# A change to a kernel

A Trainium2 kernel in raw Bass for eight cores. Each change is traced through the code before it is run; then its result is given, and at the end why.

## The inputs

From the reference program:

~~~python
kernel_name = 'mk_sandwich_d2_jaxref_r8_2bdd86'
~~~

The reference program's inputs, by name, type and shape, before any split over the cores:

~~~text
L0_attn_x: float32 [8, 512, 128]
L0_attn_Wq: float32 [128, 128]
L0_attn_gq: float32 [128]
L0_attn_bq: float32 [128]
L0_attn_Wk: float32 [128, 128]
L0_attn_gk: float32 [128]
L0_attn_bk: float32 [128]
L0_attn_Wv: float32 [128, 128]
L0_attn_gv: float32 [128]
L0_attn_bv: float32 [128]
L0_attn_Wp: float32 [128, 128]
L0_attn_bp: float32 [128]
L0_ffn_gate_w: float32 [16, 128]
L0_ffn_w1: float32 [16, 64, 128]
L0_ffn_w2: float32 [16, 128, 64]
L0_ffn_sfc1: float32 [256, 128]
L0_ffn_sfc2: float32 [256, 128]
L0_ffn_sfc3: float32 [128, 256]
L1_attn_W_Q: float32 [128, 128]
L1_attn_W_K: float32 [128, 128]
L1_attn_W_V: float32 [128, 128]
L1_attn_W_K_prime: float32 [128, 128]
L1_attn_W_O: float32 [128, 128]
L1_attn_alpha: float32 []
L1_ffn_wqkv: float32 [2, 128, 1536]
L1_ffn_q_scale: float32 [2, 64]
L1_ffn_k_scale: float32 [2, 64]
L1_ffn_wo: float32 [2, 512, 128]
L1_ffn_ln_g: float32 [2, 128]
L1_ffn_ln_b: float32 [2, 128]
L1_ffn_w1: float32 [2, 128, 682]
L1_ffn_b1: float32 [2, 682]
L1_ffn_w2: float32 [2, 341, 128]
L1_ffn_b2: float32 [2, 128]
~~~

## The kernel

This version passes the check below. Parts that the changes do not touch are left out, as marked.

~~~python
from contextlib import ExitStack
import numpy as np
import concourse.bass as bass
from concourse import mybir
ALU = mybir.AluOpType
ACT = mybir.ActivationFunctionType
AX = mybir.AxisListType
F32 = mybir.dt.float32
F32R = mybir.dt.float32r
BF16 = mybir.dt.bfloat16
U32 = mybir.dt.uint32
P = 128
B, N, D = 8, 512, 128
T = N // P
# ... lines 15 to 20 left out
EXPERTS, HID_E, SHARED = 16, 64, 256
UNITS = SHARED // P + EXPERTS * HID_E // P
HEADS, HD = 16, 8
G = HEADS // 4
LAYERS, LH, LD = 2, 8, 64
# ... lines 26 to 30 left out
def build(nc, x, wl0, gb, bp, gate, ew_a, ew_u, ew_d, wl1, alpha, wqkv, qks, wo, lngb, fw1, fb1, fw2, fb2,
          c_mat, c_sel, c_band, c_small, c_rot, c_place, out):
    ctx = ExitStack()
    with ctx:
# ... lines 35 to 38 left out
        ps = ctx.enter_context(nc.psum_tensor("ps", [P, 8, 512], F32))
        arena = ctx.enter_context(nc.sbuf_tensor("arena", [P, 8192], F32))
        arena2 = ctx.enter_context(nc.sbuf_tensor("arena2", [P, TILES * (D + 1)], F32))
# ... lines 42 to 50 left out
        bp_sb = sb("bp_sb", [P, D])
        gate_sb = sb("gate_sb", [P, EXPERTS])
        wa_sb = sb("wa_sb", [P, UNITS, P])
        wu_sb = sb("wu_sb", [P, 2, P])
        wd_sb = sb("wd_sb", [P, UNITS, D])
        w1_sb = sb("w1_sb", [P, 5, D])
# ... lines 57 to 68 left out
        ident, shift, carry, blocks = (mats[:, i, :] for i in range(4))
# ... lines 70 to 95 left out
        sig = part(2048, 3, N, arena=arena2)
        x_in = sb("x_in", [P, T, D])
        xa = sb("xa", [P, T, D])
        xb = sb("xb", [P, T, D])
        xc = xa
        o_rows = sb("o_rows", [P, T, D])
        xn = sb("xn", [P, T, D])
        xT = sb("xT", [P, N])
        hT = sb("hT", [P, N])
        y = x_in
        ln_st = sb("ln_st", [P, T, 6])
        ln_mv = sb("ln_mv", [P, T, 2])
        ln_ve = sb("ln_ve", [P, T])
        ln_rs = sb("ln_rs", [P, T])
# ... lines 110 to 123 left out
        act_h = sb("act_h", [P, 2, N])
        hid = sb("hid", [P, 2, N])
        cov = hid[:, 1, 0:D + 1]
        vv, vvw = hid[:, 0, 0:D], hid[:, 0, D:2 * D]
# ... lines 128 to 138 left out
        att = o_rows
# ... lines 140 to 151 left out
        rows_of = (y, o_rows, y)
# ... lines 153 to 164 left out
        s_w = {use: signal(f"s_w_{use}") for use in ("norm", "moe", "staged", "heads", "local")}
# ... lines 166 to 172 left out
        p_var = signal("p_var")
# ... lines 174 to 186 left out
        n_aff = signal("n_aff")
        s_var = signal("s_var")
        s_rstd = signal("s_rstd")
        s_rows = signal("s_rows")
        s_turned = signal("s_turned")
        s_cols = signal("s_cols")
        s_vone = signal("s_vone")
        a_var = signal("a_var")
        a_rstd = signal("a_rstd")
        a_rows = signal("a_rows")
# ... lines 197 to 204 left out
        s_oput = signal("s_oput")
# ... lines 206 to 212 left out
        s_silu = signal("s_silu")
        s_hid = signal("s_hid")
        s_down = signal("s_down")
# ... lines 216 to 225 left out
        s_amax = signal("s_amax")
# ... lines 227 to 235 left out
        s_lout = signal("s_lout")
        l_qkv = signal("l_qkv")
        l_sq = signal("l_sq")
# ... lines 239 to 271 left out
        LOADS = {
            "norm": [(gb_sb[:], gb), (bp_sb[:], bp)],
            "moe": [(gate_sb[:], gate), (sel_f, c_sel), (wa_sb[:], ew_a), (wu_sb[:], ew_u), (wd_sb[:], ew_d)],
            "staged": [(band_f, c_band), (rot_in, c_rot), (qks_sb[:], qks), (place_in, c_place),
                       (alpha_sb[:, 0:1], alpha)],
            "heads": [(w1_sb[:], wl1)],
# ... lines 278 to 281 left out
        LOADED = {use: 16 * len(loads) for use, loads in LOADS.items()}
# ... lines 283 to 291 left out
        KINDS = (1, 0, 2)
        TERMS = ((0, 0, 1), (0, 1, 0), (0, 1, 0))
# ... lines 294 to 302 left out
        HALF_AT = dict(turn_rows=(-20, -4), shift=(16, 43), turn_normed=(25, 51), up0=(26, 54), up1=(30, 56),
                       up2=(32, 57), down0=(36, 59), down1=(44, 63), down2=(45, 63),
                       copy_rows=(-21, 1), copy_normed=(27, 49), gelu0=(30, 57), gelu1=(39, 60), gelu2=(43, 62),
                       moments=(18, 36), normed=(20, 44), hid0=(26, 53), hid1=(28, 54), hid2=(35, 56),
                       bias=(34, 51), rows=(37, 62), last_moments=(52, 63), last_normed=(52, 66), last_added=(57, 79),
                       rstd=(18, 38), last_rstd=(61, 79))
# ... lines 309 to 330 left out
        def tiles_before(k):
            return T * (k - 1) if k <= 2 else 2 * T + 2 * (k - 3)
# ... lines 333 to 335 left out
        def _(sp):
            def store_out():
                for h in range(2):
                    half = slice(2 * h, 2 * h + 2)
                    sp.wait_ge(s_final, h + 1)
                    sp.dma_start(out_rows[:, half, :], xc[:, half, :]).then_inc(s_out, 16)
            sp.dma_start(x_in[:, :, :], x[:, 0:T, :]).then_inc(p_own, 16)
# ... lines 343 to 345 left out
            for use, loads in LOADS.items():
                for dst, src in loads:
                    sp.dma_start(dst, src).then_inc(s_w[use], 16)
            def spread(g, kind):
                dst = q_max[:, g, :] if kind == 0 else kk[:, g, kind - 1, :]
                for r in range(3):
                    src = (near, left)[TERMS[kind][r]]
                    sp.dma_start(dst[r:P:4, :].bitcast(F32), src[32 * g:32 * g + 32, kind, :].bitcast(F32))\
# ... lines 354 to 370 left out
        def _(pool):
# ... lines 372 to 375 left out
            pool.wait_ge(p_var, 1)
            pool.tensor_tensor(ln_rs[:, :], ln_ve[:, :], half_neg[:, 0:T], ALU.pow).then_inc(p_rstd, 1)
            for c in range(CHUNKS):
                r = slice(c * CHUNK, (c + 1) * CHUNK)
                pool.wait_ge(p_var, c + 2)
                pool.tensor_tensor(r_rs[:, r], r_ve[:, r], half_neg[:, 0:CHUNK], ALU.pow)
                pool.drain()
                pool.tensor_tensor(r_nm[:, r], r_mv[:, r, 0], r_rs[:, r], ALU.mult)
                pool.drain()
                pool.tensor_scalar(r_nm[:, r], r_nm[:, r], -1.0, None, ALU.mult).then_inc(p_rstd, 1)
            pool.wait_ge(n_var, 1)
# ... lines 387 to 392 stand in the diff
                pool.wait_ge(a_var, k)
                pool.tensor_tensor((ln_rs, ln_rs2)[k - 1][:, :], ln_ve[:, :], half_neg[:, 0:T], ALU.pow).then_inc(a_rstd, 1)
            pool.wait_ge(s_w["staged"], LOADED["staged"])
            pool.wait_ge(s_disp, 1)
            pool.memset(mx[:, :, :, :].bitcast(F32), 0.0)
            pool.tensor_copy(ident_r[:, :], ident)
            pool.tensor_copy(place[:, :, :], place_in[:, :, :])
            pool.memset(q_max[:, :, :].bitcast(F32), 0.0)
            for a in range(2):
                pool.tensor_copy(kk[:, :, a, :], k_ones[:, a:a + 1].unsqueeze(2).to_broadcast([P, G, N]))
            pool.drain()
# ... lines 404 to 406 left out
            pool.tensor_scalar(alpha_sb[:, 1:2], alpha_sb[:, 0:1], -1.0, 1.0, ALU.mult, ALU.add)
            pool.drain().then_inc(c_heads, 1)
            def rstd(k, m=T):
                dst = ln_rs2 if k in (2, 4) else ln_rs
                pool.wait_ge(s_var, k)
                pool.tensor_tensor(dst[:, 0:m], ln_ve[:, 0:m], half_neg[:, 0:m], ALU.pow).then_inc(s_rstd, 1)
            pool.tensor_tensor(v_aug[:, :, :, :].rearrange("p t h c -> p (t h) c"),
                               one_at_hd.unsqueeze(1).to_broadcast([P, T * HEADS, 32]),
                               zero.unsqueeze(2).to_broadcast([P, T * HEADS, 32]), ALU.add).then_inc(s_vone, 1)
            pool.memset(kT[:, :, 64:P], 0.0)
# ... lines 417 to 422 stand in the diff
                for i in range(2):
                    sc = qks_sb[:, l, i, :].unsqueeze(1).to_broadcast([P, T, LD])
                    pool.tensor_tensor(rot[:, l, 2 * i, :, :], rot_in[:, 2 * i, :, :], sc, ALU.mult)
                    for a in range(2):
                        pool.tensor_tensor(rot[:, l, 2 * i + 1, :, a * H:(a + 1) * H],
                                           rot_in[:, 2 * i + 1, :, a * H:(a + 1) * H],
                                           qks_sb[:, l, i, (1 - a) * H:(2 - a) * H].unsqueeze(1)
                                           .to_broadcast([P, T, H]), ALU.mult)
            pool.drain().then_inc(c_local, 1)
            for g in range(G - 1):
                pool.wait_ge(s_onrm, 2 * g + 2)
                first, second = (o_nrm[:, i, :, :].rearrange("p (t j) d -> p t (j d)", t=T) for i in range(2))
                pool.tensor_tensor(att[:, :, 32 * g:32 * g + 32], first, second, ALU.add).then_inc(s_att, 1)
            rstd(3)
            rstd(4)
# ... lines 438 to 441 left out
            def q_rows(l, t):
# ... lines 443 to 446 left out
                pool.tensor_tensor(qk_rows[:, 0, :], rq[:, 0, :], rq[:, 1, :], ALU.add).then_inc(l_qrow, 1)
            def norm_probs(l, t, e):
                pool.wait_ge(l_r, half_no(l, t, e))
                pool.tensor_tensor(l_p[:, e:LH:2, :], l_p[:, e:LH:2, :],
                                   l_rec[:, e:LH:2].unsqueeze(2).to_broadcast([P, PAIRS, P]), ALU.mult)\
                    .then_inc(l_pn, 1)
            for l, n in timetable():
# ... lines 454 to 468 left out
                h = half_at(n, "rstd")
                if h is not None:
                    rstd(half_norm_no(l, h), 2)
                h = half_at(n, "last_rstd")
                if h is not None and l == LAYERS - 1:
                    rstd(last_norm_no(h), 2)
        @block.scalar
        def _(act):
            act.dma_start(small[:], c_small).then_inc(s_small, 16)
            for dst, src in FIRST_LOADS:
                act.dma_start(dst, src).then_inc(s_w0, 16)
# ... lines 480 to 482 left out
            act.copy(xT[:, :], ps[:, 0, :]).then_inc(p_cols, 1)
# ... lines 484 to 491 left out
            act.wait_ge(n_aff, 1)
            for i in (2, 0, 1):
                act.activation(sig[:, i, :], ps[:, 1 + i, :], ACT.Sigmoid,
# ... lines 495 to 498 left out
            act.copy(vvw[:, :], ps[:, 4, P:2 * P]).then_inc(s_vvw, 1)
            def columns(k, dst):
                act.wait_ge(s_turned, k)
                act.copy(dst, ps[:, 0, :]).then_inc(s_cols, 1)
            act.wait_ge(a_turned, 2)
            act.copy(xT[:, :], ps[:, 0, :]).then_inc(a_cols, 1)
# ... lines 505 to 507 left out
            for n in range(UNITS):
# ... lines 509 to 512 left out
                if n >= 2:
                    act.wait_ge(s_hid, n - 1)
                act.activation(act_h[:, n % 2, :], ps[:, 1 + n % 2, :], ACT.Silu).then_inc(s_silu, 1)
            columns(1, xT[:, :])
# ... lines 517 to 538 left out
            def placed(i):
                act.wait_ge(s_placed, i + 1)
                dst = (kk[:, 0, 0, :], q_max[:, 0, :])[i]
                act.activation(dst, ps[:, (2, 6)[i], :], ACT.Identity, bias=(k_ones[:, 0:1], 0.0)[i]).then_inc(s_first, 1)
# ... lines 543 to 562 left out
            columns(2, xT[:, :])
            act.wait_ge(s_zero, 1)
            act.wait_ge(s_w["local"], LOADED["local"])
            def columns_late(l, h):
                act.wait_ge(s_turned, turn_no(l, 0, h))
# ... lines 568 to 571 left out
            def normed_columns(l, h):
                act.wait_ge(s_turned, turn_no(l, 1, h))
                act.activation(xT[:, H2 * h:H2 * h + H2], ps[:, sum_bank[h], 0:H2], ACT.Identity,
                               bias=lngb_sb[:, l, 1:2], scale=lngb_sb[:, l, 0:1]).then_inc(s_cols, 1)
            def gelu(l, h, c):
# ... lines 577 to 580 left out
                act.activation(act_h[0:m, i % 2, 0:H2], ps[0:m, up_bank[h] + c % 2, 0:H2], ACT.Gelu,
                               bias=fb1_sb[0:m, l, 1, c:c + 1]).then_inc(f_act, 1)
            def squares(l, t, c):
# ... lines 584 to 586 left out
                act.wait_ge(l_qkv, 3 * (i - 1) + (2, 1)[c])
                act.activation(sq[:, c, :], ps[:, c, :], ACT.Square).then_inc(l_sq, 1)
            def values(l, t):
                i = l * T + t + 1
                act.wait_ge(l_qkv, 3 * i)
# ... lines 592 to 653 left out
                if t is not None:
                    turned_probs(l, t, 1)
                h = half_at(n, "copy_normed")
                if h is not None:
                    normed_columns(l, h)
                for c in range(len(FF)):
                    h = half_at(n, f"gelu{c}")
                    if h is not None:
                        gelu(l, h, c)
                        if c == len(FF) - 1 and h == 1 and l + 1 < LAYERS:
                            act.activation(scratch[:, :], zero, ACT.Exp)
# ... lines 665 to 672 stand in the diff
                    dve.bn_aggr(ln_mv[:, t, :], ln_st[:, t, :])
                dve.drain()
                dve.tensor_scalar(ln_ve[:, :], ln_mv[:, :, 1], EPS, None, ALU.add).then_inc(var, 1)
            def normed(src, dst, rows=None):
                for t in range(T):
                    tile = dve.tensor_scalar(dst[:, t, :], src[:, t, :], ln_mv[:, t, 0:1], ln_rs2[:, t:t + 1],
                                             ALU.subtract, ALU.mult)
# ... lines 680 to 687 stand in the diff
                dve.drain()
                dve.tensor_scalar(ln_cov[:, :], ln_cov[:, :], 2.0 / D, None, ALU.mult)
                dve.drain()
                dve.wait_ge(rstd, k)
                dve.scalar_tensor_tensor(ln_ve[:, :], ln_rs[:, :], -EPS, ln_cov[:, :], ALU.mult, ALU.add)
                dve.drain()
                dve.tensor_tensor(ln_ve[:, :], ln_ve[:, :], ln_rs[:, :], ALU.mult)
                dve.drain()
                dve.tensor_tensor(ln_ve[:, :], ln_ve[:, :], x_vk[:, :], ALU.add).then_inc(var, 1)
                for t in range(T):
                    dve.scalar_tensor_tensor(shifted[:, t, :], src[:, t, :], ln_rs[:, t:t + 1], x_old[:, t, :],
                                             ALU.mult, ALU.add)
                dve.tensor_tensor(ln_nm[:, :], ln_mv[:, :, 0], ln_rs[:, :], ALU.mult)
                dve.drain()
                dve.tensor_tensor(ln_mv[:, :, 0], ln_nm[:, :], x_mu[:, :], ALU.add)
                dve.drain()
                dve.wait_ge(rstd, k + 1)
                normed(shifted, dst, rows)
                for t in range(T):
                    dve.tensor_scalar(x_new[:, t, :], shifted[:, t, :], ln_nm[:, t:t + 1], None, ALU.subtract)
                dve.tensor_scalar(x_vk[:, :], ln_ve[:, :], 1.0, None, ALU.add)
                dve.drain()
            dve.wait_ge(p_own, 16)
            moments(x_in, p_var)
            dve.drain()
            dve.tensor_scalar(x_vk[:, :], ln_ve[:, :], 1.0, None, ALU.add)
            dve.tensor_copy(x_mu[:, :], ln_mv[:, :, 0])
            def rest_stats(c):
                r = slice(c * CHUNK, (c + 1) * CHUNK)
                dve.wait_ge(p_rest[c], 16)
                for t in range(c * CHUNK, (c + 1) * CHUNK):
                    dve.bn_stats(r_st[:, t, :], x_rest[:, t, :])
                dve.drain()
                for t in range(c * CHUNK, (c + 1) * CHUNK):
                    dve.bn_aggr(r_mv[:, t, :], r_st[:, t, :])
                dve.drain()
                dve.tensor_scalar(r_ve[:, r], r_mv[:, r, 1], EPS, None, ALU.add).then_inc(p_var, 1)
            dve.wait_ge(p_rstd, 1)
            for t in range(T):
                dve.tensor_scalar(xn_all[:, t, 0:D], x_in[:, t, :], ln_mv[:, t, 0:1], ln_rs[:, t:t + 1],
                                  ALU.subtract, ALU.mult).then_inc(p_rows, 1)
# ... lines 729 to 731 left out
            for t in range((CHUNKS - 1) * CHUNK, REST):
                dve.tensor_scalar(xn_all[:, T + t, 0:D], x_rest[:, t, :], r_rs[:, t:t + 1], r_nm[:, t:t + 1],
                                  ALU.mult, ALU.add).then_inc(p_last, 1)
            dve.wait_ge(s_w["norm"], LOADED["norm"])
            dve.tensor_scalar(bn[:, 4, :], gb_sb[:, 1:6:2], 4.0, -4.0, ALU.mult, ALU.add)
            dve.wait_ge(p_wcov, 1)
            dve.tensor_tensor(wcov[:, :, :], ps[:, 5, 0:3 * D].rearrange("p (i d) -> p i d", i=3), w0[:, 0:3, :],
                              ALU.mult).then_inc(p_prod, 1)
            dve.tensor_copy(h_mean[:, :], ps[:, 6, 0:3])
            dve.drain()
            dve.tensor_tensor(h_sq[:, :], h_mean[:, :], h_mean[:, :], ALU.mult)
            dve.drain()
            dve.wait_ge(p_diag, 1)
            dve.tensor_tensor(bn[:, 0, :], ps[:, 7, 0:3], h_sq[:, :], ALU.subtract)
            dve.drain()
            dve.tensor_scalar(bn[:, 0, :], bn[:, 0, :], 0.0, EPS, ALU.max, ALU.add).then_inc(n_var, 1)
            dve.wait_ge(n_rstd, 1)
            dve.scalar_tensor_tensor(bn[:, 2, :], bn[:, 1, :], 4.0, gb_sb[:, 0:6:2], ALU.mult, ALU.mult)
            dve.drain()
            dve.tensor_tensor(bn[:, 0, :], bn[:, 2, :], h_mean[:, :], ALU.mult)
            dve.drain()
            dve.tensor_tensor(bn[:, 3, :], bn[:, 4, :], bn[:, 0, :], ALU.subtract).then_inc(n_aff, 1)
            dve.wait_ge(s_vvps, 1)
# ... lines 755 to 765 stand in the diff
            dve.tensor_copy(logit[:, :, :], ps[:, 6, 0:T * EXPERTS].rearrange("p (t e) -> p t e", t=T))
            dve.drain()
            for t in range(T):
                dve.max(top_v[:, t, :], logit[:, t, :])
            dve.drain()
            dve.tensor_tensor(top_d[:, :], top_v[:, :, 1], top_v[:, :, 0], ALU.subtract).then_inc(s_top, 1)
            for t in range(T):
                dve.max_index(top_i[:, t, :], top_v[:, t, :], logit[:, t, :])
            dve.drain()
            dve.tensor_copy(top_if[:, :, :], top_i[:, :, 0:2])
            dve.drain()
            iota_b = iota.unsqueeze(1).to_broadcast([P, T, EXPERTS])
            for i in range(2):
                dve.tensor_tensor(disp[:, i, :, :], iota_b,
# ... lines 780 to 785 stand in the diff
            dve.drain()
            dve.tensor_tensor(disp[:, 0, :, :], disp[:, 2, :, :], disp[:, 3, :, :], ALU.add)
# ... lines 788 to 793 stand in the diff
            dve.tensor_copy(disp_p[:, :, E:2 * E], disp[:, 1, :, :])
# ... lines 795 to 808 stand in the diff
                    .then_inc(s_left, 1)
            def maxima(n):
                s, qt, j = n // 16, n // 4 % 4, n % 4
                if s >= 2 and n % 16 == 0:
                    dve.wait_ge(s_mps, s - 1)
                dve.wait_ge(s_aps, n + 1)
                c = 32 * j + 3 + 4 * (s % 2)
                dve.tensor_reduce(mx[:, s % 2, qt, c:c + 1], ps[:, 3 + n % 3, :], AX.X, ALU.max,
                                  negate=True).then_inc(s_amax, 1)
            def output(s):
                g, a = divmod(s, 2)
# ... lines 820 to 825 left out
                dve.scalar_tensor_tensor(o_nrm[:, a, :, :], o[:, :, 0:HD], alpha_sb[:, a:a + 1],
                                         rec[:, :].unsqueeze(2).to_broadcast([P, T * 4, HD]), ALU.mult, ALU.mult)\
                    .then_inc(s_onrm, 1)
                if a == 1 and g == G - 1:
                    dve.drain()
                    first, second = (o_nrm[:, i, :, :].rearrange("p (t j) d -> p t (j d)", t=T) for i in range(2))
                    dve.tensor_tensor(att[:, :, 32 * g:32 * g + 32], first, second, ALU.add)
            dve.wait_ge(c_heads, 1)
            remainder(KINDS[0])
            remainder(KINDS[1])
            for k in range(BODIES):
                s, r = k // STEP - 1, k % STEP
                if k == 1:
                    remainder(KINDS[2])
                if k < EXPS:
                    maxima(2 * k)
                    maxima(2 * k + 1)
                if r == 7 and s >= 1:
# ... lines 844 to 851 stand in the diff
                    dve.bn_stats(half_st[:, i, 0, :], rows_of[l][:, 2 * h + i, 0:64])
                    dve.bn_stats(half_st[:, i, 1, :], ps[:, up_bank[h], 64 * i:64 * i + 64])
                dve.drain()
                for i in range(2):
                    dve.bn_aggr(ln_mv[:, i, :], half_st[:, i, :, :].rearrange("p a s -> p (a s)"))
                dve.drain()
                dve.tensor_scalar(ln_ve[:, 0:2], ln_mv[:, 0:2, 1], EPS, None, ALU.add).then_inc(s_var, 1)
            def half_normed(l, h):
                dve.wait_ge(s_rstd, half_norm_no(l, h))
                for i in range(2):
                    for dst, src in ((xn[:, 2 * h + i, 0:64], rows_of[l][:, 2 * h + i, 0:64]),
                                     (xn[:, 2 * h + i, 64:P], ps[:, up_bank[h], 64 * i:64 * i + 64])):
                        last = dve.tensor_scalar(dst, src, ln_mv[:, i, 0:1], ln_rs[:, i:i + 1],
                                                 ALU.subtract, ALU.mult)
                    last.then_inc(s_rows, 1)
                dve.drain()
            def hidden(l, h, c):
# ... lines 869 to 872 left out
                dve.scalar_tensor_tensor(hid[0:m, i % 2, 0:H2], ps[0:m, up_bank[h] + c % 2, H2:N],
                                         fb1_sb[0:m, l, 0, c:c + 1], act_h[0:m, i % 2, 0:H2],
                                         ALU.add, ALU.mult).then_inc(f_hid, 1)
            def bias_added(l, h):
                src, dst = (v[:, 2 * h:2 * h + 2, :] for v in (rows_of[l], rows_of[l + 1]))
                dve.tensor_tensor(dst, src, fb2_sb[:, l, :].unsqueeze(1).to_broadcast([P, 2, D]), ALU.add)
            def ff_rows(l, h):
                dst = rows_of[l + 1][:, 2 * h:2 * h + 2, :]
                dve.drain()
                dve.wait_ge(f_down, chunk_no(l, h, 2) + 1)
                dve.tensor_tensor(dst, dst, ps[:, sum_bank[h], 0:H2].rearrange("p (t d) -> p t d", t=2), ALU.add)
                if l + 1 < LAYERS:
                    rows_ready(2)
                else:
                    dve.drain()
            def sums(l, t):
                i = l * T + t + 1
                dve.wait_ge(l_sq, 2 * i)
                if i >= 2:
                    dve.wait_ge(l_rnq, i - 1)
                dve.tensor_reduce(ssq[:, :, :], sq[:, :, :].rearrange("p i (h d) -> p i h d", d=LD), AX.X, ALU.add)
                dve.drain()
# ... lines 895 to 901 stand in the diff
                src = ps[:, c, :].rearrange("p (h d) -> p h d", d=LD)
                cos = rot[:, l, 2 * c, t, :].unsqueeze(1).to_broadcast([P, LH, LD])
                dve.tensor_tensor(pa, src, cos, ALU.mult)
                for a in range(2):
                    sin = rot[:, l, 2 * c + 1, t, a * H:(a + 1) * H].unsqueeze(1).to_broadcast([P, LH, H])
                    last = dve.tensor_tensor(pb[:, :, a * H:(a + 1) * H], src[:, :, (1 - a) * H:(2 - a) * H], sin,
                                             ALU.mult)
                if c == 0:
                    last.then_inc(l_qprod, 1)
                else:
                    dve.drain()
                    dve.tensor_tensor(ra[:, :, :], ra[:, :, :], rb[:, :, :], ALU.add).then_inc(l_kread, 1)
            def scaled_k(l, t):
# ... lines 915 to 918 left out
                dve.tensor_tensor(qk_rows[:, 1, :].rearrange("p (h d) -> p h d", d=LD), ra[:, :, :],
                                  rn[:, t, 1, :].unsqueeze(2).to_broadcast([P, LH, LD]), ALU.mult)\
                    .then_inc(l_krow, 1)
            def local_scale(l, t):
                dve.wait_ge(l_rnq, l * T + t + 1)
                dve.tensor_scalar(l_sc[:, t % 2, :], rn[:, t, 0, :], 8.0, None, ALU.mult)
            def local_max(l, t, e):
# ... lines 926 to 930 left out
                dve.tensor_tensor(l_nb[:, r], l_mx[:, r], l_sc[:, t % 2, r], ALU.mult).then_inc(l_max, 1)
            def reciprocals(l, t, e):
                r = slice(e, LH, 2)
                dve.wait_ge(l_exp, half_no(l, t, e))
                dve.tensor_reduce(l_sum[:, r], l_p[:, r, :], AX.X, ALU.add)
                dve.drain()
                dve.reciprocal(l_rec[:, r], l_sum[:, r]).then_inc(l_r, 1)
            def last_moments(h):
                for i in range(2):
                    dve.bn_stats(ln_st[:, i, :], y[:, 2 * h + i, :])
                dve.drain()
                for i in range(2):
                    dve.bn_aggr(ln_mv[:, i, :], ln_st[:, i, :])
                dve.drain()
                dve.tensor_scalar(ln_ve[:, 0:2], ln_mv[:, 0:2, 1], EPS, None, ALU.add).then_inc(s_var, 1)
            def last_normed(h):
                dve.wait_ge(s_rstd, last_norm_no(h))
                for i in range(2):
                    dve.tensor_scalar(xn[:, 2 * h + i, :], y[:, 2 * h + i, :], ln_mv[:, i, 0:1],
                                      ln_rs[:, i:i + 1], ALU.subtract, ALU.mult)
                dve.drain()
            def last_added(h):
                half = slice(2 * h, 2 * h + 2)
                dve.tensor_tensor(xc[:, half, :], xc[:, half, :], xn[:, half, :], ALU.add).then_inc(s_final, 1)
            def output_added(l, t):
                dve.wait_ge(l_wo, l * T + t + 1)
                dve.tensor_tensor(rows_of[l][:, t, :], rows_of[l][:, t, :], ps[:, 7, 0:D], ALU.add)\
                    .then_inc(l_res, 1)
            dve.wait_ge(c_local, 1)
            dve.wait_ge(s_w["local"], LOADED["local"])
            for l, n in timetable():
                h = half_at(n, "moments")
# ... lines 963 to 999 left out
                for c in range(len(FF)):
                    h = half_at(n, f"hid{c}")
                    if h is not None:
                        hidden(l, h, c)
                h = half_at(n, "rows")
                if h is not None:
                    ff_rows(l, h)
                if l == LAYERS - 1:
                    h = half_at(n, "last_moments")
                    if h is not None:
                        last_moments(h)
                    h = half_at(n, "last_normed")
                    if h is not None:
                        last_normed(h)
                    h = half_at(n, "last_added")
                    if h is not None:
# ... lines 1016 to 1025 stand in the diff
                return last
            def stir(bank, times):
                for _ in range(times):
                    pe.matmul(ps[:, bank, :], calm[:, 0:P], calm[:, :], start=True, stop=True)
            pe.wait_ge(s_w0, FIRST_LOADED)
            pe.wait_ge(p_one, 1)
            def gram(i):
                last = pe.matmul(ps[:, 4, 0:D + 1], xn_all[:, i, 0:D], xn_all[:, i, :],
                                 start=(i == 0), stop=(i == TILES - 1))
                return last
            turn(xn_all[:, :, 0:D], ps[:, 0, :], p_rows).then_inc(p_turned, 1)
# ... lines 1037 to 1039 left out
            for i in range(3):
                pe.matmul(ps[:, 1 + i, :], w0[:, i, :], xT[:, :], start=True, stop=True).then_inc(p_h, 1)
# ... lines 1042 to 1048 left out
            stir(0, 1)
# ... lines 1050 to 1054 left out
            stir(0, 2)
            pe.wait_ge(p_prod, 1)
            for i in range(3):
                last = pe.matmul(ps[:, 7, i:i + 1], wcov[:, i, :], one, start=True, stop=True)
            last.then_inc(p_diag, 1)
            stir(0, 16)
            pe.wait_ge(s_sig, 1)
            for t in range(T):
                last = pe.transpose(ps[:, 3, t * P:(t + 1) * P], sig[:, 2, t * P:(t + 1) * P], ident)
            last.then_inc(a_turned, 1)
            stir(0, 3)
            pe.wait_ge(a_cols, 1)
            for t in range(T):
                last = pe.matmul(ps[:, 4, 0:P], v_rows[:, t, :], v_rows[:, t, :], start=(t == 0), stop=(t == T - 1))
            last.then_inc(s_vvps, 1)
            stir(0, 1)
# ... lines 1071 to 1084 stand in the diff
            pe.wait_ge(a_var, 2)
            stir(0, 5)
            turn(xn, ps[:, 0, :], a_rows).then_inc(a_turned, 1)
            stir(7, 2)
            pe.wait_ge(a_cols, 2)
            pe.wait_ge(s_w["moe"], LOADED["moe"])
            pe.wait_ge(c_moe, 1)
            for t in range(T):
                last = pe.matmul(ps[:, 6, t * EXPERTS:(t + 1) * EXPERTS], xT[:, t * P:(t + 1) * P], gate_sb[:, :],
                                 start=True, stop=True)
            last.then_inc(s_logit, 1)
            def down(n):
                pe.wait_ge(s_hid, n + 1)
# ... lines 1098 to 1104 stand in the diff
                    for t in range(T):
                        last = pe.matmul(ps[0:3 * EXPERTS, 5, t * P:(t + 1) * P], disp_p[:, t, :], ident_bf[:, :],
                                         start=True, stop=True)
                    last.then_inc(s_dispps, 1)
                if n >= 2:
                    pe.wait_ge(s_hid, n - 1)
                pe.matmul(ps[:, 1 + n % 2, :], wa_sb[:, n, :], xT[:, :], start=True, stop=True)
                if n < 2:
                    last = pe.matmul(ps[:, 3 + n % 2, :], wu_sb[:, n, :], xT[:, :], start=True, stop=True)
                else:
                    if n == 2:
# ... lines 1116 to 1120 left out
            down(UNITS - 1)
            stir(0, 8)
            pe.wait_ge(s_var, 1)
            stir(0, 10)
            pe.wait_ge(s_var, 2)
            stir(0, 5)
            turn_rows(1, xn)
            stir(5, 3)
            pe.wait_ge(s_cols, 1)
            pe.wait_ge(c_heads, 1)
            pe.wait_ge(s_w["heads"], LOADED["heads"])
            def project_heads(kind):
                pe.matmul(ps[:, KIND_BANK[kind], :], w1_sb[:, kind, :], xT[:, :], start=True, stop=True).then_inc(s_proj, 1)
            def scores_for_maxima(n):
# ... lines 1135 to 1144 left out
                if n >= 3:
                    pe.wait_ge(s_amax, n - 2)
                pe.matmul(ps[:, 3 + n % 3, :], q_max[r, g, qt * P:(qt + 1) * P], kk[r, g, a, :],
                          start=True, stop=True).then_inc(s_aps, 1)
            def turn_maxima(s):
                g, a = divmod(s, 2)
                stir(7, 2)
                pe.matmul(ps[:, 7, :], ident_r[:, :], q_max[:, g, :], start=True, stop=False, skip_group_check=True)
                pe.wait_ge(s_amax, 16 * (s + 1))
                for qt in range(T):
                    last = pe.matmul(ps[:, 7, qt * P:(qt + 1) * P], mx[:, a, qt, :], ident_r[:, :],
                                     start=False, stop=True, skip_group_check=True)
# ... lines 1157 to 1170 left out
            def weigh(w, h):
# ... lines 1172 to 1176 left out
                for j in range(4):
                    last = pe.matmul(ps[32 * j:32 * j + 32, 6, half], v_aug[:, kt, 4 * (s // 2) + j, :],
                                     prob[:, w % 3, j, half], start=(kt == 0 and h == 0), stop=(kt == T - 1),
                                     skip_group_check=True)
                last.then_inc(s_pv, 1)
            def turn_output(s):
                pe.wait_ge(s_oT, s + 1)
                for t in range(T):
                    last = pe.transpose(ps[:, 7, t * P:(t + 1) * P], oT[:, t * P:(t + 1) * P], ident)
                last.then_inc(s_ops, 1)
            def project_values():
                for t in range(T):
                    last = pe.matmul(ps[:, 7, t * P:(t + 1) * P], xT[:, t * P:(t + 1) * P], w1_sb[:, 3, :],
                                     start=True, stop=True)
                last.then_inc(s_vps, 1)
            def place_first(i):
                kind, bank = KINDS[i], (2, 6)[i]
                pe.wait_ge(s_near, i + 1)
                pe.matmul(ps[:, bank, :], place[:, 2 * i, :], near[:, kind, :], start=True, stop=False)
                pe.wait_ge(s_left, i + 1)
                pe.matmul(ps[:, bank, :], place[:, 2 * i + 1, :], left[:, kind, :], start=False, stop=True)\
# ... lines 1198 to 1200 left out
            stir(6, 1)
            place_first(0)
            stir(6, 2)
            place_first(1)
            stir(7, 3)
            free = (s_vaug, 1)
            for k in range(BODIES):
# ... lines 1208 to 1217 left out
                if e < 3:
                    stir(6, 3)
                if k > EXPS and e < EXPS:
                    stir(5, 2)
                if 3 <= e < EXPS + 3:
                    weigh((e - 3) // 2, (e - 3) % 2)
                if r == 0 and 0 <= s < STEPS:
                    pe.wait_ge(*free)
                    turn_maxima(s)
                    free = (s_shift, s + 1)
                if r == 7 and s >= 1:
# ... lines 1229 to 1242 stand in the diff
            pe.wait_ge(s_var, 4)
            stir(2, 5)
            def turn_half(l, what, h):
                k = turn_no(l, what, h)
                src = (rows_of[l], xn)[what]
                for i in range(2):
                    pe.wait_ge(s_rows, tiles_before(k) + i + 1)
                    o = H2 * (1 - what) + P * i
                    last = pe.transpose(ps[:, sum_bank[h], o:o + P], src[:, 2 * h + i, :], ident)
                last.then_inc(s_turned, 1)
            def project(l, t, c):
# ... lines 1254 to 1259 stand in the diff
                i = l * T + t + 1
                rows, turned = ((l_qrow, l_qps), (l_krow, l_kps))[c]
                pe.wait_ge(rows, i)
                for a in range(PAIRS):
                    last = pe.transpose(ps[:, 6 - c, a * P:(a + 1) * P], qk_rows[:, c, a * P:(a + 1) * P], ident)
                last.then_inc(turned, 1)
            def local_masks(l, t):
                if l or t:
                    pe.wait_ge(l_exp, 2 * (l * T + t))
                if l and not t:
                    pe.wait_ge(f_hid, chunk_no(l - 1, 1, 2) + 1)
                masked = band[:, 0 if t else 1, :].unsqueeze(1).to_broadcast([P, PAIRS, P])
                for e in range(2):
                    pe.matmul(ps[:, 3 + e, :].rearrange("p (a c) -> p a c", a=PAIRS), ident_bf[:, :], masked,
                              start=True, stop=False, skip_group_check=True)
            def local_scores(l, t):
# ... lines 1276 to 1278 left out
                for a in range(PAIRS):
                    for w in range(2):
                        for e in range(2):
                            d, q = slice(64 * e, 64 * e + 64), slice(64 * w, 64 * w + 64)
                            last = pe.matmul(ps[q, 3 + e, a * P:(a + 1) * P].rearrange("p (b c) -> p b c", c=64),
                                             qT[d, t % 2, a, q], windows[d, a, 0:2, :] if w == 0 else windows[d, a, 0:4:3, :],
                                             start=False, stop=(a == PAIRS - 1), skip_group_check=True)
                            if a == PAIRS - 1 and w == 1:
                                last.then_inc(l_s, 1)
            def turn_probs(l, t, e):
                if t + 1 < T:
                    pe.wait_ge((l_kT, l_qT)[e], l * T + t + 2)
                if e == 0:
                    stir(5, 1)
                pe.wait_ge(l_pn, half_no(l, t, e))
                for a in range(PAIRS):
                    last = pe.transpose(ps[:, 5 + e, a * P:(a + 1) * P], l_p[:, 2 * a + e, :], ident)
                last.then_inc(l_pps, 1)
            def local_weigh(l, t):
# ... lines 1298 to 1301 left out
                for a in range(PAIRS):
                    for w in range(2):
                        for e in range(2):
                            h, q = 2 * a + e, slice(64 * w, 64 * w + 64)
                            last = pe.matmul(ps[64 * e:64 * e + 64, 7, a * P + 64 * w:a * P + 64 * w + 64],
                                             (v_mix, v_loc)[w][:, t, h * LD:(h + 1) * LD], l_pT[:, e, a, q],
                                             start=(a == 0 and w == 0), stop=(a == PAIRS - 1 and w == 1),
                                             skip_group_check=True)
# ... lines 1310 to 1327 left out
            def ff_up(l, h, c):
# ... lines 1329 to 1333 left out
                for a in range(2):
                    w = (1 - a) * HID_F + o
                    last = pe.matmul(ps[0:m, up_bank[h] + c % 2, H2 * a:H2 * a + H2], fw1_sb[:, l, w:w + m],
                                     xT[:, H2 * h:H2 * h + H2], start=True, stop=True)
                last.then_inc(f_up, 1)
            def ff_down(l, h, c):
                i, m = chunk_no(l, h, c), FF[c][1]
                pe.wait_ge(f_hid, i + 1)
                for t in range(2):
                    last = pe.matmul(ps[:, sum_bank[h], t * P:(t + 1) * P], hid[0:m, i % 2, t * P:(t + 1) * P],
                                     fw2_sb[0:m, l, c, :], start=(c == 0 and t == 0), stop=(c == 2),
                                     skip_group_check=True)
                last.then_inc(f_down, 1)
            pe.wait_ge(c_local, 1)
            pe.wait_ge(s_w["local"], LOADED["local"])
            turn_half(0, 0, 0)
            turn_half(0, 0, 1)
            for l, n in timetable():
# ... lines 1352 to 1361 left out
                if t is not None:
                    pe.wait_ge(s_cols, turn_no(l, 0, t // 2))
                    project(l, t, 1)
                    if l == 0 and n < AT["mask"]:
                        stir(4, 4)
# ... lines 1367 to 1394 left out
                if h is not None:
                    shift_upper(l, h)
                    if l == LAYERS - 1 and h == 1:
                        stir(5, 8)
                h = half_at(n, "turn_normed")
                if h is not None:
                    turn_half(l, 1, h)
                    if l == LAYERS - 1 and h == 1:
                        stir(5, 2)
# ... lines 1404 to 1454 left out
def kernel(**inputs):
# ... lines 1456 to 1461 left out
    def rows(v, shape):
# ... lines 1463 to 1467 left out
    arrays = {
        "wl0": np.stack([i[L0 + w].T for w in ("Wq", "Wk", "Wv", "Wp")], axis=1),
        "gb": np.stack([i[L0 + w] for w in ("gq", "bq", "gk", "bk", "gv", "bv")], axis=1),
        "bp": rows(i[L0 + "bp"], (P, D)),
        "gate": i[F0 + "gate_w"].T,
        "ew_a": cat([i[F0 + "sfc1"].T, i[F0 + "w1"].reshape(EXPERTS * HID_E, D).T]).reshape(D, UNITS, P),
        "ew_u": i[F0 + "sfc2"].T.reshape(D, 2, P),
        "ew_d": cat([i[F0 + "sfc3"].T, i[F0 + "w2"].transpose(0, 2, 1).reshape(EXPERTS * HID_E, D)], 0)
                .reshape(UNITS, P, D).transpose(1, 0, 2),
        "wl1": np.stack([i[L1 + w].T for w in ("W_Q", "W_K", "W_K_prime", "W_V", "W_O")], axis=1),
        "alpha": rows(i[L1 + "alpha"].reshape(1, 1), (P, 1)),
        "wqkv": i[F1 + "wqkv"].reshape(LAYERS, D, 3, INNER).transpose(1, 0, 2, 3),
        "qks": rows(np.stack([i[F1 + "q_scale"], i[F1 + "k_scale"]], axis=1)[None], (P, LAYERS, 2, LD)),
# ... lines 1481 to 1485 left out
        "fb2": rows(i[F1 + "b2"][None], (P, LAYERS, D)),
# ... lines 1487 to 1502 left out
~~~

## The check

Each version is built for the chip and then run in the instruction-level simulator with its race detector on. The run must end, and the outputs must be finite and agree with the reference within bounds. A version can fail by a data race, a semaphore race, a deadlock, NaN or inf, wrong values, a read of memory that it has not written, or a refusal by the build. The simulator fills memory that was never written with NaN and refuses most reads of bytes that still belong to an earlier tile.

## Change 1, to the kernel above

~~~diff
--- before.py
+++ after.py
@@ -387,6 +387,7 @@
             pool.tensor_tensor(bn[:, 1, :], bn[:, 0, :], half_neg[:, 0:3], ALU.pow).then_inc(n_rstd, 1)
             pool.wait_ge(s_w["moe"], LOADED["moe"])
             pool.wait_ge(s_w0, FIRST_LOADED)
+            pool.wait_ge(n_aff, 1)
             pool.tensor_copy(ident_bf[:, :], ident)
             pool.tensor_copy(sel[:, :, :], sel_f[:, :, :]).then_inc(c_moe, 1)
             for k in range(1, 3):
@@ -417,6 +418,7 @@
             pool.memset(v_mix[:, 0, :], 0.0)
             rstd(1)
             rstd(2)
+            pool.wait_ge(s_amax, 16)
             pool.tensor_copy(band[:, :, :], band_f[:, :, :])
             H = LD // 2
             for l in range(LAYERS):
@@ -665,8 +667,10 @@
         @block.vector
         def _(dve):
             H = LD // 2
-            def moments(src, var):
+            def moments(src, var, ready=None, count=0):
                 for t in range(T):
+                    if ready is not None:
+                        dve.wait_ge(ready, count + t + 1)
                     dve.bn_stats(ln_st[:, t, :], src[:, t, :])
                 dve.drain()
                 for t in range(T):
@@ -680,8 +684,8 @@
                     if rows:
                         tile.then_inc(rows, 1)
                 dve.drain()
-            def residual_norm(k, src, x_old, shifted, x_new, dst, var, rstd, rows):
-                moments(src, var)
+            def residual_norm(k, src, ready, count, x_old, shifted, x_new, dst, var, rstd, rows):
+                moments(src, var, ready, count)
                 for t in range(T):
                     dve.scalar_tensor_tensor(shifted[:, t, :], src[:, t, :], ln_mv[:, t, 0:1], x_old[:, t, :],
                                              ALU.subtract, ALU.mult, accum_out=ln_cov[:, t:t + 1])
@@ -755,11 +759,7 @@
             dve.tensor_tensor(vv[:, :], ps[:, 4, 0:P], blocks, ALU.mult).then_inc(s_vv, 1)
             dve.wait_ge(s_sig, 3)
             dve.tensor_tensor(sig[:, 0, :], sig[:, 0, :], sig[:, 1, :], ALU.mult).then_inc(s_qk, 1)
-            dve.wait_ge(s_oput, 1)
-            dve.tensor_tensor(xb[:, :, :], ps[:, 3, :].rearrange("p (t d) -> p t d", t=T),
-                              bp_sb[:, :].unsqueeze(1).to_broadcast([P, T, D]), ALU.add)
-            dve.drain()
-            residual_norm(1, xb, x_in, o_rows, xa, xn, a_var, a_rstd, a_rows)
+            residual_norm(1, ps[:, 3, :].rearrange("p (t d) -> p t d", t=T), s_oput, 0, x_in, o_rows, xa, xn, a_var, a_rstd, a_rows)
             def rows_ready(tiles):
                 dve.drain().then_inc(s_rows, tiles)
             dve.wait_ge(s_logit, 1)
@@ -780,6 +780,12 @@
                                   top_if[:, :, i].unsqueeze(2).to_broadcast([P, T, EXPERTS]), ALU.is_equal)
             dve.drain()
             dve.wait_ge(s_topw, 1)
+            def unit(n):
+                dve.wait_ge(s_silu, n + 1)
+                if n >= 2:
+                    dve.wait_ge(s_down, n - 1)
+                dve.tensor_tensor(hid[:, n % 2, :], ps[:, 3 + n % 2, :], act_h[:, n % 2, :], ALU.mult)\
+                    .then_inc(s_hid, 1)
             for i in range(2):
                 dve.tensor_tensor(disp[:, 2 + i, :, :], disp[:, i, :, :],
                                   top_w[:, i, :].unsqueeze(2).to_broadcast([P, T, EXPERTS]), ALU.mult)
@@ -788,6 +794,7 @@
             dve.drain()
             E = EXPERTS
             dve.tensor_copy(disp_p[:, :, 0:E], disp[:, 0, :, :])
+            unit(0)
             dve.drain()
             dve.tensor_tensor(disp[:, 1, :, :], disp[:, 0, :, :], disp_p[:, :, 0:E], ALU.subtract)
             dve.drain()
@@ -795,14 +802,9 @@
             dve.drain()
             dve.tensor_tensor(disp_p[:, :, 2 * E:3 * E], disp[:, 1, :, :], disp_p[:, :, E:2 * E], ALU.subtract)\
                 .then_inc(s_disp, 1)
-            for n in range(UNITS):
-                dve.wait_ge(s_silu, n + 1)
-                if n >= 2:
-                    dve.wait_ge(s_down, n - 1)
-                dve.tensor_tensor(hid[:, n % 2, :], ps[:, 3 + n % 2, :], act_h[:, n % 2, :], ALU.mult)\
-                    .then_inc(s_hid, 1)
-            dve.wait_ge(s_down, UNITS)
-            residual_norm(1, ps[:, 7, :].rearrange("p (t d) -> p t d", t=T), xa, o_rows, xb, xn, s_var, s_rstd, s_rows)
+            for n in range(1, UNITS):
+                unit(n)
+            residual_norm(1, ps[:, 7, :].rearrange("p (t d) -> p t d", t=T), s_down, UNITS - 1, xa, o_rows, xb, xn, s_var, s_rstd, s_rows)
             def remainder(kind):
                 dve.wait_ge(s_near, KINDS.index(kind) + 1)
                 dve.tensor_tensor(left[:, kind, :], ps[:, KIND_BANK[kind], :], near[:, kind, :].bitcast(F32), ALU.subtract)\
@@ -844,8 +846,7 @@
                     output(s - 1)
             dve.wait_ge(s_att, G - 1)
             rows_ready(T)
-            dve.wait_ge(s_lout, 1)
-            residual_norm(3, ps[:, 1, :].rearrange("p (t d) -> p t d", t=T), xb, o_rows, xc, y, s_var, s_rstd, s_rows)
+            residual_norm(3, ps[:, 1, :].rearrange("p (t d) -> p t d", t=T), s_lout, 0, xb, o_rows, xc, y, s_var, s_rstd, s_rows)
             def half_moments(l, h):
                 dve.wait_ge(l_shps, 2 * l + h + 1)
                 for i in range(2):
@@ -895,7 +896,7 @@
                 dve.tensor_scalar(ssq[:, :, :], ssq[:, :, :], 1e-24, None, ALU.max).then_inc(l_ss, 1)
             def rotated(l, t, c):
                 i = l * T + t + 1
-                dve.wait_ge(l_sq, 2 * i - c)
+                dve.wait_ge(l_qkv, 3 * (i - 1) + (2, 1)[c])
                 if i >= 2:
                     dve.wait_ge((l_qrow, l_krow)[c], i - 1)
                 pa, pb = (rq[:, i, :].rearrange("p (h d) -> p h d", d=LD) for i in range(2)) if c == 0 else (ra, rb)
@@ -1016,10 +1017,8 @@
                         last_added(h)
         @block.tensor
         def _(pe):
-            def turn(src, dst, rows=None, count=0, idle=None):
+            def turn(src, dst, rows=None, count=0):
                 for t in range(T):
-                    if idle is not None:
-                        stir(idle, 1)
                     if rows:
                         pe.wait_ge(rows, count + (t + 1))
                     last = pe.transpose(dst[:, t * P:(t + 1) * P], src[:, t, :], ident)
@@ -1071,14 +1070,16 @@
             pe.wait_ge(s_vv, 1)
             pe.matmul(ps[:, 4, P:2 * P], vv[:, :], w0[:, 3, :], start=True, stop=True).then_inc(s_vvwps, 1)
             stir(0, 1)
+            pe.wait_ge(s_w["norm"], LOADED["norm"])
+            pe.matmul(ps[:, 3, :], ident, bp_sb[:, :].unsqueeze(1).to_broadcast([P, T, D]),
+                      start=True, stop=False, skip_group_check=True)
             pe.wait_ge(s_vvw, 1)
             pe.wait_ge(s_qk, 1)
             for t in range(T):
-                last = pe.matmul(ps[:, 3, t * P:(t + 1) * P], sig[:, 0, t * P:(t + 1) * P], vvw[:, :],
-                                 start=True, stop=True)
-            last.then_inc(s_oput, 1)
+                pe.matmul(ps[:, 3, t * P:(t + 1) * P], sig[:, 0, t * P:(t + 1) * P], vvw[:, :],
+                          start=False, stop=True, skip_group_check=True).then_inc(s_oput, 1)
             def turn_rows(k, src):
-                turn(src, ps[:, 0, :], s_rows, tiles_before(k), idle=5).then_inc(s_turned, 1)
+                turn(src, ps[:, 0, :], s_rows, tiles_before(k)).then_inc(s_turned, 1)
             stir(0, 10)
             pe.wait_ge(a_var, 1)
             stir(0, 10)
@@ -1098,7 +1099,8 @@
                 for t in range(T):
                     last = pe.matmul(ps[:, 7, t * P:(t + 1) * P], hid[:, n % 2, t * P:(t + 1) * P], wd_sb[:, n, :],
                                      start=(n == 0 and t == 0), stop=(n == UNITS - 1), skip_group_check=True)
-                last.then_inc(s_down, 1)
+                    if n == UNITS - 1 or t == T - 1:
+                        last.then_inc(s_down, 1)
             for n in range(UNITS):
                 if n == 2:
                     pe.wait_ge(s_disp, 1)
@@ -1229,14 +1231,13 @@
                     pe.wait_ge(*free)
                     turn_output(s - 1)
                     free = (s_onrm, s)
-            stir(2, 8)
+            stir(2, 5)
             turn_rows(2, att)
             stir(2, 2)
             pe.wait_ge(s_cols, 2)
             for t in range(T):
-                last = pe.matmul(ps[:, 1, t * P:(t + 1) * P], xT[:, t * P:(t + 1) * P], w1_sb[:, 4, :],
-                                 start=True, stop=True)
-            last.then_inc(s_lout, 1)
+                pe.matmul(ps[:, 1, t * P:(t + 1) * P], xT[:, t * P:(t + 1) * P], w1_sb[:, 4, :],
+                          start=True, stop=True).then_inc(s_lout, 1)
             stir(2, 6)
             pe.wait_ge(s_var, 3)
             stir(2, 10)
@@ -1254,6 +1255,8 @@
                 i = l * T + t + 1
                 if i >= 2:
                     pe.wait_ge((l_qprod, l_kread, l_v)[c], i - 1)
+                    if c < 2:
+                        pe.wait_ge(l_sq, 2 * (i - 1) - c)
                 pe.matmul(ps[:, c, :], hT[:, t * P:(t + 1) * P], wqkv_sb[:, l, c, :],
                           start=True, stop=True).then_inc(l_qkv, 1)
             def turn_q_or_k(l, t, c):
~~~

### Trace

1. The diff, hunk by hunk.
 - Pool: `wait_ge(n_aff, 1)` before `ident_bf`, and `wait_ge(s_amax, 16)` before `band`.
 - `moments` and `residual_norm`: a per-tile wait `ready >= count + t + 1`.
 - Vector: the biased copy into `xb` goes; norm 1 reads PSUM bank 3 directly under `s_oput`.
 - `unit(n)` is factored out; `unit(0)` moves ahead of `s_disp`.
 - The norms over banks 7 and 1 wait per tile on `s_down` and `s_lout`.
 - `rotated` waits on `l_qkv` where it waited on `l_sq`.
 - PE: idle stirs go; a bias matmul enters bank 3; `s_oput`, `s_lout` and the last `s_down` count tiles; `stir(2, 8)` becomes 5; `project` gains an `l_sq` wait.

2. Can the Pool waits close a cycle? `n_aff` comes from vector after `n_rstd`, which Pool increments just before the new wait. The vector instructions between need `gb_sb` and values already in hand, so the first wait is met. `s_amax >= 16` needs maxima 0 to 15, in bodies k = 0 to 7. They need `c_heads`, which Pool signalled earlier, as it did `s_vone`; `rstd(1)` and `rstd(2)` also stand before the wait. `c_local` follows, and its printed users come after the body loop. Some lines of that loop are left out; the printed ones show no cycle.

3. The bias matmul. It writes all 512 columns of bank 3 with `start=True`; four matmuls with `start=False` then add 128 columns each. By the Trainium skill's PSUM page, the first clears the bank's bits, overwrites and sets them, so the next four accumulate. The result is `bp + sig.T @ vvw`, as before. `s_w["norm"]` covers both loads (32), so `bp_sb` is written first. The earlier transposes in bank 3 are consumed before `a_cols` reaches 1, as far as the printed waits tell; ACT's copy there is left out. The output is given as [P, 512] and the moving operand as [P, 4, 128]; the counts match, and the printed lines do not settle whether the builder also wants equal ranks.

4. Does the loss of `xb` leave a reader without data? `xb` is next written as `x_new` of the bank 7 norm and read as `x_old` of norm 3. In the first norm every use of `src` now goes to bank 3, and each instruction has one PSUM tensor beside SBUF `x_old`. The next writer of bank 3 is the up matmul n = 0, behind `a_cols >= 2`, hence behind `turn(xn, ..., a_rows)`, and the rows come after the last read of `src` in vector order. The bank is not overwritten early.

5. Semaphore counts of the tiled waits. `UNITS` = 2 + 8 = 10. Units 0 to 8 each add one, giving 9; unit 9 adds four, giving 10, 11, 12, 13. `moments` waits for 9 + t + 1, the same numbers. For `s_oput` and `s_lout` the increments are 1 to 4 and the waits 1 to 4. `unit(n)` waits on `s_down >= n - 1`, at most 8, which the last tiles do not disturb. The tile data is complete for each wait.

6. Is the bank free when the tile is? First trip of norm 1: PE matmul t = 0 completes, `s_oput` = 1, and vector runs `bn_stats(ln_st[:, 0, :], src[:, 0, :])` on `ps[:, 3, 0:128]`. PE has no wait between t = 0 and t = 1, so it writes `ps[:, 3, 128:256]`, on the same 128 partitions of the same bank. Middle trip: vector reads columns 128 to 255 while PE may write 256 to 383. Last trip: t = 3 has no later writer. The removed whole-group wait ordered these; the new one orders only equal columns. The PSUM page says a TensorE write and a VectorE read in one bank and quadrant collide even on disjoint columns, and that the hardware does not stall. So the bytes are ordered and the bank accesses are not.

7. The same question for the other two norms. In unit 9 PE writes bank 7 tile by tile while vector, after `s_down >= 10`, reads tile 0. Bank 1 repeats it: `s_lout` = 1 admits a read of columns 0 to 127 while PE goes on to 128 to 255. No wait of PE on vector lies inside either loop.

8. `unit(0)` earlier: can it deadlock or overwrite? It needs `s_silu >= 1`, from the n = 0 up matmul, which needs no `s_disp`. PE asks for `s_disp` only at n = 2. `hid[:, 0]` also holds `vv` and `vvw`; their PE reads finished before `s_oput` reached 4. The n = 2 write of bank 3 is behind PE's `wait_ge(s_hid, n - 1)`, value 1. The later `unit(1)` to `unit(9)` keep the order of `s_hid`. This move holds.

9. `rotated`. ACT's `squares` waits `l_qkv >= 3 * (i - 1) + (2, 1)[c]` and reads `ps[:, c, :]`; vector now waits for exactly that value and reads the same bank. For i = 1, c = 1 both start at `l_qkv` = 1. Formerly `l_sq >= 1` held vector until the square had finished, and for c = 0 `l_sq >= 2`. Is the overwrite covered? The new `project` wait for i = 2 is `l_sq >= 2` for c = 0 and 1 for c = 1, right for the order c = 1, then 0. Data are safe. Yet ScalarE and VectorE read one bank with no order; the PSUM page counts reads against reads as a collision too. `rq` and `ra` keep their `l_qrow` and `l_krow` guards; whether they share bytes with `sq` lies in lines left out.

10. The stirs. Removing `idle=5` only drops writes to bank 5, and `stir(2, 5)` shortens a run into a scratch bank. No printed wait depended on them.

11. Weighing. Values, counts and progress come out right: accumulation holds, the semaphores match, and the `project` wait closes the overwrite of banks 0 and 1. What remains is unordered bank access: PE writes against vector reads in bank 3 first, then banks 7 and 1, then ACT against vector reads in bank 1. The earliest met is bank 3 in norm 1, where PE issues its four matmuls without pause. The forecast is a PSUM bank conflict there; the doubt is whether the detector judges by bank or only by bytes, since by bytes alone the version would pass.

Verdict before the run: it fails with a data race (chance of passing: 47 in 100).

### Result

The version failed with a data race.

~~~text
PsumBankConflict: PSUM bank conflict (core 0): DVE READ(ps) and the earlier PE WRITE(ps) both use PSUM bank 3, partitions 0-31, and nothing orders them: the earlier instruction is PE instruction #84 and engine DVE is only synchronized with PE instructions through #81.
Prior Instruction I-2280 :  PE Matmult out=[dt.float32@ps_set+1920:[[4096, 128], [1, 128]]] in=[dt.float32@hid_set+128:[[1024, 128], [1, 128]], dt.float32@arena2_set+2432:[[4128, 128], [1, 128]]] start_tensor_calc=False stop_tensor_calc=True tile_size=(128, 128) tile_position=(0, 0)  update:S[s_oput]++1
Current Instruction I-1177 : DVE BNStats wait:S[s_oput]>=1 out=[dt.float32@ln_st_set:[[24, 128], [1, 6]]] in=[dt.float32@ps_set+1536:[[4096, 128], [1, 128]]] 
~~~

## Trying a fix

Step 6 found this; step 7 extends it to banks 7 and 1. DVE reads offset 1536 after `s_oput` reaches 1, ordered only through PE #81; PE #84 writes offset 1920, bank 3. One repair is to await all four tiles, and to have `rotated` await `l_sq` as it did before, as step 9 shows.

~~~diff
--- before.py
+++ after.py
@@ -671,5 +671,5 @@
                 for t in range(T):
                     if ready is not None:
-                        dve.wait_ge(ready, count + t + 1)
+                        dve.wait_ge(ready, count + T)
                     dve.bn_stats(ln_st[:, t, :], src[:, t, :])
                 dve.drain()
@@ -897,5 +897,5 @@
             def rotated(l, t, c):
                 i = l * T + t + 1
-                dve.wait_ge(l_qkv, 3 * (i - 1) + (2, 1)[c])
+                dve.wait_ge(l_sq, 2 * i - c)
                 if i >= 2:
                     dve.wait_ge((l_qrow, l_krow)[c], i - 1)
~~~

The first read now waits for `s_oput` 4, `s_down` 13 or `s_lout` 4, exactly the totals PE reaches without waiting on vector inside those groups. The restored `l_sq` wait puts each ACT square before the vector read of its bank, and the added `project` waits ask for counts already implied. No buffer or increment changes. The remaining risk is a second fault in the moved `unit(0)` or the Pool waits, whose neighbours are partly left out; it looks small. Chance of passing: 88 in 100.

The patched version passed the check.

The run confirms that waits for all four tiles in `moments`, with `l_sq` restored in `rotated`, pass the check; the patched version was not run on a chip. The patch cures the bank 3 fault but gives up overlapping a tile's statistics with later tiles' matmuls; the split increments remain without that use. The changes for banks 7 and 1 and for `rotated` were not tested separately.

## Why change 1 failed

The deciding rule is in the message ("both use PSUM bank 3") and agrees with the Trainium skill's PSUM page: two engines in one bank and quadrant collide even on disjoint columns. Before the change only `last.then_inc(s_oput, 1)` released vector, after all four tiles.

On a chip the output would be at risk if the accesses overlapped: the page reports an error status and mostly wrong data for colliding readers (not run).

The trace in hindsight. The forecast was right. Step 6 decided it: "the new one orders only equal columns". The message names a later write than that step's first example, t = 3, but the same unordered loop. The result settles the doubt of step 11: the detector judges by bank. It also settles the rank doubt of step 3, since the build accepted the bias matmul. The failing run stopped before it could show anything of step 7's banks 7 and 1 or step 9's ACT and vector reads. The patched version orders both, so its pass does not show whether the detector would report reads against reads. Its pass does bear out steps 2, 3 and 8, of which 2 and 3 rested partly on left-out lines and said so. Of step 5 it bears out the totals 4, 13 and 4; it no longer uses the waits for the smaller counts.

To carry over. When one wait on a whole group of matmuls is split into waits per tile, check whether tiles still to be written share a PSUM bank and quadrant with the tile being read; disjoint columns do not suffice.
